# A change to a kernel

A Trainium2 kernel in raw Bass. Each change is traced through the code before it is run; then its result is given, and at the end why.

## The inputs

From the reference program:

~~~python
kernel_name = 'mk_adj_preln_d2_adj_r2_659172'
_drawn_inputs = setup_inputs
def setup_inputs(seed: int=0):
    np.random.seed(seed)
    _w = jnp.asarray
    def _rec_inputs():
        import jax
        import jax.numpy as jnp
        _gk = jax.random.key(seed)
        x = -0.0005207 + 1.001 * jax.random.normal(jax.random.fold_in(_gk, 1), (8192, 128), jnp.float32)
        _a = jax.random.bernoulli(jax.random.fold_in(_gk, 2), 0.00195312, (8192, 8192))
        _a = jnp.logical_or(_a, jnp.swapaxes(_a, -1, -2))
        _a = jnp.logical_or(_a, jnp.eye(8192, dtype=bool))
        _af = _a.astype(jnp.float32)
        adj = _af
        return (x, adj)
    x, adj = _rec_inputs()
    def _L0_gnn_setup():
        import jax, jax.numpy as jnp
        import numpy as np
        N = 4096
        D = 128
        ALPHA = 0.2
        NEG_INF = -9000000000000000.0
        key = jax.random.key(seed)
        k1, k2, k3, k4, k5, k6 = jax.random.split(key, 6)
        inputs = jax.random.normal(k1, (N, D), dtype=jnp.float32)
        adj = (jax.random.uniform(k2, (N, N)) < 32.0 / N).astype(jnp.float32)
        adj = jnp.maximum(adj, jnp.eye(N, dtype=jnp.float32))
        cmt_weight = jax.random.uniform(k3, (N, 1), dtype=jnp.float32)
        W = jax.random.normal(k4, (D, D), dtype=jnp.float32) * (1.0 / np.sqrt(D))
        a1 = jax.random.normal(k5, (D, 1), dtype=jnp.float32) * 0.1
        a2 = jax.random.normal(k6, (D, 1), dtype=jnp.float32) * 0.1
        return {'inputs': inputs, 'adj': adj, 'cmt_weight': cmt_weight, 'W': W, 'a1': a1, 'a2': a2}
    _L0_gnn_all = _L0_gnn_setup()
    _L0_gnn_in = {k: v for k, v in _L0_gnn_all.items() if k in ('cmt_weight', 'W', 'a1', 'a2')}
    del _L0_gnn_all
    def _L1_gnn_setup():
        import jax, jax.numpy as jnp
        import numpy as np
        N = 10000
        D = 128
        F = 128
        K = F // 8
        key = jax.random.key(seed)
        k1, k2, k3, k4, k5 = jax.random.split(key, 5)
        h = jax.random.normal(k1, (N, D), dtype=jnp.float32)
        adj = jax.random.uniform(k2, (N, N), dtype=jnp.float32)
        W1 = jax.random.normal(k3, (D, K), dtype=jnp.float32) * 0.05
        W2 = jax.random.normal(k4, (K, D, F), dtype=jnp.float32) * 0.05
        b = jax.random.normal(k5, (K, F), dtype=jnp.float32) * 0.05
        return {'h': h, 'adj': adj, 'W1': W1, 'W2': W2, 'b': b}
    _L1_gnn_all = _L1_gnn_setup()
    _L1_gnn_in = {k: v for k, v in _L1_gnn_all.items() if k in ('W1', 'W2', 'b')}
    del _L1_gnn_all
    return {'x': x, 'adj': adj, 'L0_gnn_cmt_weight': _L0_gnn_in['cmt_weight'], 'L0_gnn_W': _L0_gnn_in['W'], 'L0_gnn_a1': _L0_gnn_in['a1'], 'L0_gnn_a2': _L0_gnn_in['a2'], 'L1_gnn_W1': _L1_gnn_in['W1'], 'L1_gnn_W2': _L1_gnn_in['W2'], 'L1_gnn_b': _L1_gnn_in['b']}
def setup_inputs(seed=0):
    import zlib
    import numpy as np
    out = dict(_drawn_inputs(seed))
    spreads = {}
    factors = {'L0_gnn_a1': 6.427, 'L1_gnn_b': 6.357}
    for name, (base, spread) in spreads.items():
        noise = np.random.default_rng([zlib.crc32(name.encode()), seed]).standard_normal(out[name].shape)
        drawn = base * np.exp(spread * noise) if base else spread * noise
        out[name] = jnp.asarray(drawn.astype(out[name].dtype))
    for name, factor in factors.items():
        out[name] = (out[name] * factor).astype(out[name].dtype)
    return out
~~~

## The kernel

This version passes the check below. Parts that the changes do not touch are left out, as marked.

~~~python
from contextlib import ExitStack
import concourse.bass as bass
from concourse import mybir
FP32 = mybir.dt.float32
BF16 = mybir.dt.bfloat16
FP32R = mybir.dt.float32r
U8 = mybir.dt.uint8
U16 = mybir.dt.uint16
ALU = mybir.AluOpType
ACT = mybir.ActivationFunctionType
AX = mybir.AxisListType
EPS = 1e-5
SLOPE = 0.2
EDGE = 64.0
def build(nc, x, adj, W, a1, a2, W1, W2, b, out):
    N, D = x.shape
# ... lines 17 to 21 left out
    NT = NB * T
    C = T // 2
    HB = 512
# ... lines 25 to 27 left out
    SQ = 32
    A = P // SQ
    COLS = BLK // A
# ... lines 31 to 34 left out
    assert GR == COLS and IT * 2 * A == N // GR
    def group(ib, c):
        return ib // 2 * (2 * A) + ib % 2 + 2 * c
# ... lines 38 to 43 left out
    with ctx:
# ... lines 45 to 48 left out
        def sem(name):
            return ctx.enter_context(nc.semaphore(name))
        adj_sb = sb("adj_sb", [P, A, HT * BLK])
# ... lines 52 to 61 left out
        small = sb("small", [P, HB + D])
# ... lines 63 to 67 left out
        ones = sb("ones", [P, P])
# ... lines 69 to 81 left out
        bcol = sb("bcol", [P, NT])
        qcol = sb("qcol", [P, NT])
        zcol = sb("zcol", [P, NT])
        ext = sb("ext", [P, 2])
        ext2 = sb("ext2", [2, 1])
        extd = sb("extd", [2, 2])
        gmm = sb("gmm", [P, 2])
        shifts = sb("shifts", [P, 3])
        hsum = sb("hsum", [P, 2 * NB])
        hsum1 = sb("hsum1", [P, 1])
        whsum = sb("whsum", [P, D])
        den = sb("den", [P, T])
        empty = sb("empty", [P, T])
        rden = sb("rden", [P, T])
        whx = wh_mask[:, 0:NT * (D + 2)].rearrange("p (n f) -> p n f", f=D + 2)
        wh = whx[:, :, 0:D]
        fcol = whx[:, :, D:D + 2]
        w_sb = wx_sb[:, 0:D]
        wa = wx_sb[:, D:D + 2]
        m8 = wh_mask[:, NT * (D + 2):].bitcast(U8).rearrange("p (s c x) -> p s c x", s=2, c=A)
        m8_squares = wh_mask[:, NT * (D + 2):].rearrange("p (h c t s y) -> p h c t y s", h=2, c=A, t=T, s=SQ)
        mt_squares = mt[:, :, :, :].rearrange("p s c n -> p (s c n)").bitcast(FP32)\
            .rearrange("p (h y t c r) -> p h c t y r", h=2, y=2, t=T, c=A)
# ... lines 105 to 111 stand in the diff
        w1T = small[0:K, 3 * D:4 * D]
        xn8 = p_sb[:, 0:2, :].rearrange("p s (t f) -> p s t f", f=D)
        hT4 = zb[:, :, :].rearrange("p s (g n) -> p s g n", g=2)
        zrow = p_sb[:, 2, :]
        ut_flat = ut[:, :, :].rearrange("p t f -> p (t f)")
        def rows_of(i):
            if i == 0:
                return xt[:, :, :]
            if i < 5:
                return spare[:, i - 1, :].rearrange("p (t f) -> p t f", f=D)
            if i < 7:
                return prod[:, T * (i - 5):T * (i - 4), :]
            return ut_flat[:, 0:T * D].rearrange("p (t f) -> p t f", f=D)
        stat8 = p_sb[:, 3, 0:NT * 6].rearrange("p (t s) -> p t s", s=6)
        mv8 = p_sb[:, 3, NT * 6:NT * 8].rearrange("p (t s) -> p t s", s=2)
        std8 = p_sb[:, 3, NT * 8:NT * 9]
        rstd8 = p_sb[:, 3, NT * 9:NT * 10]
        adj_halves = adj_sb[:, :, :].rearrange("p c (t h n) -> p c t h n", t=T, h=2)
        masks = adj_sb[:, :, :].rearrange("p s n -> p (s n)").bitcast(U8)\
            .rearrange("p (s i c n b) -> p s i c n b", s=4, i=2, c=2, b=4)
        masks_w = adj_sb[:, :, :].rearrange("p s n -> p (s n)").bitcast(U16)\
            .rearrange("p (s i w) -> p s i w", s=4, i=2)
# ... lines 134 to 136 left out
        mt_ps = [bank("mt_ps0"), bank("mt_ps1")]
# ... lines 138 to 140 left out
        h_ps = bank("h_ps")
        zbf = zb[:, :, :].rearrange("p s n -> p (s n)")
        acc_ps = [*mt_ps, *ot_ps[0:2]]
        y_ps = [*hw_ps, u_ps, h_ps]
        ROW = D + 1
        GROUPS = [(0, 3), (3, 6), (6, 8)]
        NODE = h_ps[:, D:D + K]
        BIAS = h_ps[:, D + K:D + K + D]
        par_in = sem("par_in")
        par1_in = sem("par1_in")
        w2_in = sem("w2_in")
        x_in = [sem(f"x_in{i}") for i in range(NB)]
        consts = sem("consts")
        setup_pe = sem("setup_pe")
        setup_act = sem("setup_act")
        setup_dve = sem("setup_dve")
        stats8 = sem("stats8")
        mv8_done = sem("mv8_done")
        std8_done = sem("std8_done")
        rstd8_done = sem("rstd8_done")
        xn8_done = sem("xn8_done")
        xnT_done = sem("xnT_done")
        hT_done = sem("hT_done")
        wh_done = sem("wh_done")
        wh_copied = sem("wh_copied")
        wh_scaled = sem("wh_scaled")
        xn8_pool = sem("xn8_pool")
# ... lines 168 to 173 stand in the diff
        adj_in = [sem(f"adj_in{c}") for c in range(A)]
        adj_cast = [[sem(f"adj_cast{h}{c}") for c in range(A)] for h in range(2)]
        squared = sem("squared")
        mt_stored = [sem("mt_stored0"), sem("mt_stored1")]
        p_ready = sem("p_ready")
        p_used = [sem(f"p_used{r}") for r in range(4)]
        ot_copied = sem("ot_copied")
        ot_done = sem("ot_done")
        den_step = sem("den_step")
        den_read = sem("den_read")
        xt_in = sem("xt_in")
        u_read = sem("u_read")
        x1_step = sem("x1_step")
        mv_done = sem("mv_done")
        std_done = sem("std_done")
        rstd_done = sem("rstd_done")
        xn_done = sem("xn_done")
        hps_done = sem("hps_done")
        h_done = sem("h_done")
        node_done = sem("node_done")
        node_copied = sem("node_copied")
        hw_done = sem("hw_done")
# ... lines 196 to 227 left out
        first_dve = dve_count(True, NT, 0)
        first_act = act_count(True, NT, 0)
        def ends_block(jg):
            return isinstance(jg, int) and jg == IT - 1
        def attention_loop(eng, turn, start_block=None, end_block=None, alone=False, loads=False):
            def one_block(ib, finish, last):
                if start_block:
                    start_block(ib, last)
                if alone or not finish:
                    turn(ib * IT, ib, 0, finish, False)
                ahead = 2 if loads and not finish else 1 if alone or not finish else 0
                behind = IT - 2 if loads and last else IT - 1
                if ahead == 2:
                    turn(ib * IT + 1, ib, 1, finish, False)
                with eng.Fori(ahead, behind) as jg:
                    turn(ib * IT + jg, ib, jg, finish, False)
                if behind == IT - 2:
                    turn(ib * IT + behind, ib, behind, finish, False)
                turn(ib * IT + IT - 1, ib, IT - 1, finish, last)
                if end_block:
                    end_block(ib)
            one_block(0, False, False)
# ... lines 250 to 260 stand in the diff
        def load_xt(eng, pb):
            eng.wait_ge(mv_done, T * pb + 1)
            for c in range(A):
                eng.dma_start(xt[c * SQ:(c + 1) * SQ, :, :], x_v[bass.ds(group(pb, c), 1)]
                              .rearrange("g r t f -> (g r) t f")).then_inc(xt_in, 16)
        @block.sync
        def _(sp):
# ... lines 268 to 279 stand in the diff
                        load_xt(sp, ib - 1)
            def turns(ib, first, rows=False):
                for jg in range(first, IT):
                    turn(ib * IT + jg, ib, jg, rows and jg == 1)
            turns(0, 1)
            sp.dma_start(wcat[:, 0:K * D].rearrange("c (k f) -> c k f", f=D),
                         W2.rearrange("k c f -> c k f")).then_inc(w2_in, 16)
            turns(1, 0)
            with sp.Fori(0, NB - 2) as before:
                turns(before + 2, 0, True)
            for c in range(A):
                sp.wait_ge(adj_cast[1][c], NB * IT)
            for p in range(2):
                sp.wait_ge(mt_stored[p], 16 * 2 * IT)
            def load_messages(s):
                o = ORDER[s]
                sp.dma_start(msgs[:, o * T:(o + 1) * T, :, :].rearrange("p n c f -> p (n c f)").bitcast(FP32),
                             msg_d[:, o * T:(o + 1) * T, :].rearrange("p n f -> p (n f)").bitcast(FP32))\
                  .then_inc(msgs_in[s], 16)
            def load_masks(ii, s):
                q = s % 4
                if isinstance(ii, int) and s >= 4:
                    sp.wait_ge(conv_dve, dve_count(True, (s - 3) * T - 1, 1))
                    sp.wait_ge(conv_act, act_count(True, (s - 3) * T - 1, 1))
                elif not isinstance(ii, int):
                    sp.wait_ge(conv_dve, first_dve + (ii - 1) * NT + (s - 3) * T)
                    sp.sem_inc(past_sp, 1)
                    done = act_count(True, (s + 5) * T - 1, 1) if s < 4 else first_act + (s - 3) * T
                    sp.wait_ge(conv_act, (ii - 1) * NT + done)
                    sp.sem_inc(past_sp, 1)
                sp.dma_start(masks_w[:, q, :, :],
                             maskT_d[ORDER[s], bass.ds(2 * ii, 2), :, :].rearrange("i p w -> p i w"))\
                  .then_inc(masks_in[q], 16)
            def load_kept(ii):
                sp.wait_ge(out_ready, ii * 4 + 4)
                sp.dma_start(keeps[:, :, :], keep_d[:, bass.ds(2 * T * ii, 2 * T), :]).then_inc(keeps_in, 16)
            for s in range(4):
                load_masks(0, s)
            sp.wait_ge(squared, A * NB * NB)
            sp.wait_ge(kept, (ORDER[0] + 1) * T + 2)
            load_messages(0)
            for p in range(2):
                sp.wait_ge(mt_stored[p], 16 * NB * IT)
            for r in range(4):
                sp.wait_ge(p_used[r], 4 * NB * IT)
            for s in range(1, NB - 1):
                sp.wait_ge(kept, (ORDER[s] + 1) * T + 2)
                load_messages(s)
            for s in range(4, NB):
                load_masks(0, s)
            load_kept(0)
            with sp.Fori(0, NB // 2 - 1) as before:
                for s in range(NB):
                    load_masks(before + 1, s)
                sp.wait_ge(kept, NT + 2)
                load_kept(before + 1)
        @block.gpsimd
        def _(pool):
            pool.sem_inc(prod_read, 1)
            pool.sem_inc(kept, 1)
            pool.memset(zeros16[:, :], 0.0).then_inc(consts, 1)
            pool.memset(eps[:, :], EPS).then_inc(consts, 1)
            pool.dma_start(w_sb[:, :], W).then_inc(par_in, 16)
            pool.dma_start(a12[:, 0:1], a1).then_inc(par_in, 16)
            pool.dma_start(a12[:, 1:2], a2).then_inc(par_in, 16)
            pool.memset(ident[:, :], 0.0).then_inc(consts, 1)
            pool.wait_ge(consts, 3)
            pool.affine_select(out=ident[:, :], in_=ident[:, :], compare_op=ALU.not_equal, fill=1.0, base=0,
                               pattern=[[-1, P]], channel_multiplier=1).then_inc(consts, 1)
# ... lines 349 to 354 stand in the diff
            def norm(i):
                pool.wait_ge(rstd8_done, i + 1)
                if i >= 2:
                    pool.wait_ge(xnT_done, 2 * (i - 1))
                for t in range(HT, T):
                    n = T * i + t
                    ins = pool.tensor_scalar(xn8[:, i % 2, t, :], rows_of(i)[:, t, :], mv8[:, n, 0:1], rstd8[:, n:n + 1],
                                             ALU.subtract, ALU.mult)
                ins.then_inc(xn8_pool, 1)
            norm(0)
            pool.wait_ge(setup_act, 2)
# ... lines 366 to 371 stand in the diff
                pool.wait_ge(msg_out[p], 16 * count)
                pool.wait_ge(keep_out[p], 16 * count)
                pool.sem_inc(kept, 1)
            def fold(m):
                for r, n in enumerate((8, 4, 2)):
                    if r:
                        pool.wait_ge(fold_step, 3 * m + r)
                    pool.tensor_tensor(prod[:, 0:n, :], prod[:, 0:n, :], prod[:, n:2 * n, :], ALU.add)\
                        .then_inc(fold_step, 1)
                pool.wait_ge(fold_step, 3 * m + 3)
                pool.tensor_tensor(msg32[:, :], prod[:, 0, :], prod[:, 1, :], ALU.add).then_inc(prod_read, 1)
            def finish_tile(p, u, m):
                confirm(1 - p, u + 1)
                for g in range(2):
                    pool.wait_ge(hw_scaled[g], 2 * m + 3)
                fold(m)
                high, low = msg[:, p, 0:D], msg[:, p, D:2 * D]
                pool.wait_ge(prod_read, m + 2)
                pool.sem_inc(past_pool, 1)
                pool.tensor_copy(high, msg32[:, :]).then_inc(cut_step, 1)
                pool.wait_ge(cut_step, 2 * m + 1)
                pool.tensor_tensor(low, msg32[:, :], high.bitcast(FP32), ALU.subtract).then_inc(cut_step, 1)
                pool.wait_ge(cut_step, 2 * m + 2)
                pool.sem_inc(past_pool, 1)
# ... lines 396 to 399 left out
                pool.sem_inc(past_pool, 1)
# ... lines 401 to 406 left out
            def start_block(ib, last):
                if not last:
                    if not (isinstance(ib, int) and ib == 0):
# ... lines 410 to 412 left out
            def finish_block(ib):
                with pool.Fori(0, IT) as jg:
                    for p in range(2):
                        u = ib * IT + jg
# ... lines 417 to 426 left out
            pool.wait_ge(squared, A * NB * NB)
            for mi in range(T):
# ... lines 429 to 431 left out
                else:
                    pool.wait_ge(keep_out[1 - p], 16 * (u + 1))
                    pool.sem_inc(kept, 1)
# ... lines 435 to 438 left out
                pool.tensor_copy(msgs[:, m, 0, :], msg32[:, :]).then_inc(cut_step, 1)
                pool.wait_ge(cut_step, 2 * m + 1)
                pool.tensor_tensor(msgs[:, m, 1, :], msg32[:, :], msgs[:, m, 0, :].bitcast(FP32), ALU.subtract)\
                    .then_inc(cut_step, 1)
                pool.wait_ge(node_copied, 2 * m + 3)
                pool.wait_ge(xn_done, m + 1)
                pool.dma_start(keep_d[:, m:m + 1, :], keep[:, p:p + 1, :]).then_inc(keep_out[p], 16)
            pool.wait_ge(keep_out[1], 16 * (IT * NB + 1))
            pool.sem_inc(kept, 1)
        @block.scalar
        def _(act):
            for i in range(2):
                load_x(act, i, (2, 3))
            act.sem_inc(node_copied, 1)
            act.sem_inc(hw_scaled[0], 1)
            act.sem_inc(hw_scaled[1], 1)
            act.wait_ge(consts, 2)
            act.activation(std[:, :], eps[:, :], ACT.Sqrt)
            load_quadrants(act, 0, 0, 0, (2, 3))
            act.sem_inc(out_stored, 128)
            def deviation(i):
# ... lines 460 to 467 stand in the diff
                    if i == 2:
                        act.wait_ge(f1_done, g + 1)
                    act.activation(hT4[:, i % 2, g, :], mt_ps[g][:, :], ACT.Relu,
                                   accum_out=hsum[:, 2 * i + g:2 * i + g + 1]).then_inc(hT_done, 1)
            def take_wh(i):
                for g, (t0, t1) in enumerate(GROUPS):
                    act.wait_ge(wh_done, 3 * i + g + 1)
                    act.activation(whx[:, T * i + t0:T * i + t1, :].rearrange("p t f -> p (t f)"),
                                   ot_ps[g][:, 0:(t1 - t0) * (D + 2)], ACT.Copy).then_inc(wh_copied, 1)
# ... lines 477 to 482 stand in the diff
                act.wait_ge(adj_in[c], 16 * A * count)
                act.wait_ge(squared, squared_before)
                act.activation(m8[:, h, c, :].rearrange("p (t n) -> p t n", n=COLS), adj_halves[:, c, :, h, :],
                               ACT.Copy, scale=EDGE).then_inc(adj_cast[h][c], 1)
            deviation(0)
            load_quadrants(act, 0, 0, 1, (2, 3))
            act.wait_ge(setup_pe, 1)
# ... lines 490 to 497 stand in the diff
                if i + 1 < NB:
# ... lines 499 to 510 stand in the diff
            for h in range(2):
# ... lines 512 to 528 stand in the diff
            def relu_h(m):
                act.wait_ge(hps_done, m + 2)
                act.activation(hT[:, :], h_ps[:, 0:D], ACT.Relu).then_inc(h_done, 1)
            def finish_tile(k, p, u, m, t, pb, cast_ahead=None, relu_done=False):
                if k == 1:
                    act.wait_ge(mv_done, m + 2)
                    act.activation(std[:, :], mv[:, 1:2], ACT.Sqrt, bias=eps[:, :]).then_inc(std_done, 1)
                if k == 2:
                    if cast_ahead:
                        cast_ahead()
                if k == 2:
                    if not relu_done:
                        relu_h(m)
                    act.wait_ge(node_done, m + 1)
                    act.activation(node[:, :], NODE, ACT.Copy).then_inc(node_copied, 1)
                    act.wait_ge(kept, m + 1)
                    act.activation(keep[:, p, D:2 * D], BIAS, ACT.Copy).then_inc(node_copied, 1)
                    act.wait_ge(node_copied, 2 * m + 3)
                    act.wait_ge(prod_read, m + 1)
                if k >= 2:
                    for g in ((0, 1) if k == 2 else (2, 3)):
                        act.wait_ge(hw_done, 4 * m + g + 1)
                        for j in range(4):
                            head = 4 * g + j
                            ins = act.activation(prod[:, head, :], hw_ps[g % 2][:, j * D:(j + 1) * D], ACT.Copy,
                                                 scale=node[:, head:head + 1])
                        ins.then_inc(hw_scaled[g % 2], 1)
            def copy_sums(ib):
                if not (isinstance(ib, int) and ib == 0):
                    act.wait_ge(u_read, T * ib)
                    act.wait_ge(den_read, ib)
                for h, (t0, t1) in enumerate(GROUPS):
# ... lines 561 to 564 left out
                    act.activation(ut[:, t0:t1, :].rearrange("p t f -> p (t f)"),
                                   ot_ps[h][:, 0:(t1 - t0) * ROW], ACT.Copy).then_inc(ot_copied, 1)
            def convert(ii, first, t):
                s, r = t // T, t % 2
                for ib in range(2):
                    if not on_dve(first, t, ib):
# ... lines 571 to 573 left out
                        act.activation(mask32[:, r, ib, :], masks[:, s % 4, ib, t % T // 4, :, t % 4], ACT.Copy)\
                           .then_inc(conv_act, 1)
            def turn(i, ib, jg, finish, last):
                for p in range(2):
                    n = 2 * i + p
                    ends = ends_block(jg) and p == 1
                    sums_wait = ends and not finish
                    for k in range(C):
# ... lines 582 to 585 left out
                        if k == 0:
                            act.wait_ge(squared, A * n + A)
                            act.dma_start(maskT_d[bass.ds(2 * jg + p, 1), bass.ds(ib, 1), :, :]
# ... lines 589 to 598 left out
                        ahead = None if last else lambda: cast(2 * p + 1, 0, i + 2, 2 * A * i + 2 * p + 2)
                        if finish:
                            u = i - IT
                            finish_tile(k, p, u, 2 * u + p, 2 * jg + p, ib - 1, ahead)
                        elif k == 2 and ahead:
                            ahead()
                        if k < 2 and not last:
                            cast(2 * p, k, i + 2, A * (2 * i + k) + 2 * p + 1)
                        if k == (3 if sums_wait else 2) and not last:
                            cast(2 * p + 1, 1, i + 2, A * (2 * i + 1) + 2 * p + 2)
            attention_loop(act, turn, loads=True)
            def take_bank(ii, ib):
                act.wait_ge(conv_used[1][ib], (ii + 1) * (NT // 2))
                act.wait_ge(y_turned, 4 * ii + 4)
                act.activation(yT[:, 2 * ib * HB:(2 * ib + 1) * HB], acc_ps[2 * ib][:, :], ACT.Copy, scale=1.0 / EDGE)\
                   .then_inc(y_act, 1)
            def store_out(ii, h):
                act.wait_ge(out_ready, 4 * ii + 2 * h + 6)
                for c in range(A):
                    act.dma_start(out_v[bass.ds(ii * 2 * A + 2 * c + h, 1)].rearrange("g r t f -> (g r) t f"),
# ... lines 619 to 648 left out
            act.wait_ge(out_stored, 16 * A * NB + 128)
        @block.tensor
        def _(pe):
            pe.sem_inc(hps_done, 1)
            pe.sem_inc(y_turned, 4)
# ... lines 654 to 661 left out
            pe.transpose(u_ps[:, 0:D], w_sb[:, :], ident[:, :]).then_inc(setup_pe, 1)
            pe.wait_ge(setup_act, 1)
            pe.matmul(h_ps[:, 0:2], tr_sb[:, :], a12[:, :], start=True, stop=True).then_inc(setup_pe, 1)
            def turn_x(i, g):
# ... lines 666 to 668 left out
                for j in range(4):
                    ins = pe.transpose(mt_ps[g][:, j * D:(j + 1) * D], xn8[:, i % 2, 4 * g + j, :], ident[:, :])
# ... lines 671 to 680 left out
                            ins.then_inc(wh_done, 1)
            for g in range(2):
                turn_x(0, g)
            pe.wait_ge(setup_act, 2)
            idle_run(4, h_ps)
            for i in range(NB):
                if i + 1 < NB:
                    for g in range(2):
                        turn_x(i + 1, g)
                project(i)
                if i == 0:
                    pe.wait_ge(f1rep_done, 1)
                    for g in range(2):
                        pe.matmul(hw_ps[g][:, :], f1rep, hT4[:, 0, g, :], start=True, stop=True).then_inc(f1_done, 1)
                elif i < NB - 1:
                    idle_run(4, h_ps)
            pe.wait_ge(hT_done, 2 * NB)
            pe.wait_ge(par1_in, 32)
            pe.transpose(mt_ps[1][0:K, 0:D], wcat[:, K * D:K * D + K], ident[:, :]).then_inc(setup_pe, 1)
            idle_run(6, mt_ps[0])
            pe.wait_ge(setup_dve, 4)
            pe.transpose(h_ps[0:2, 0:P], ext[:, :], ident[:, :]).then_inc(setup_pe, 1)
# ... lines 703 to 715 stand in the diff
                    pe.wait_ge(h_done, m + 1)
                    pe.matmul(h_ps[:, D:D + K + D], hT[:, :], wcat[:, K * D:], start=True, stop=True)\
                      .then_inc(node_done, 1)
                if k >= 2:
                    for g in ((0, 1) if k == 2 else (2, 3)):
                        pe.wait_ge(hw_scaled[g % 2], 2 * m + g // 2 + 1)
                        pe.matmul(hw_ps[g % 2][:, :], hT[:, :], wcat[:, g * HB:(g + 1) * HB], start=True, stop=True)\
                          .then_inc(hw_done, 1)
            def finish_turn_h(m):
                pe.wait_ge(xn_done, m + 1)
                pe.wait_ge(node_copied, 2 * m + 1)
                pe.transpose(h_ps[:, 0:D], xn[:, :], ident[:, :]).then_inc(hps_done, 1)
            def half_turn(ib, jg, p, finish, last):
                i = ib * IT + jg
                n = 2 * i + p
                m = 2 * (i - IT) + p
                if not finish:
                    pe.wait_ge(wh_scaled, n + 2)
                    pe.sem_inc(past_pe, 1)
                for k in range(C):
                    for b_ in range(2):
                        r = 2 * (k % 2) + b_
                        pe.wait_ge(p_ready, 2 * (C * n + k) + b_ + 1)
                        begin = isinstance(jg, int) and jg == 0 and p == 0 and k == 0 and b_ == 0
                        end = ends_block(jg) and p == 1 and k == C - 1 and b_ == 1
                        rows = whx[:, bass.ds((2 * jg + p) * T + 2 * k + b_, 1), 0:ROW].rearrange("p t f -> p (t f)")
                        for h, (t0, t1) in enumerate(GROUPS):
                            if begin and finish:
                                pe.sem_inc(past_pe, 1)
                                pe.wait_ge(ot_copied, 3 * ib - 2 + h)
                                pe.sem_inc(past_pe, 1)
                            for t in range(t0, t1):
                                ins = pe.matmul(ot_ps[h][:, (t - t0) * ROW:(t - t0 + 1) * ROW],
                                                p_sb[:, r, t * P:(t + 1) * P], rows, start=begin and t == t0, stop=end and t == t1 - 1)
                            if end and h < 2:
                                ins.then_inc(ot_done, 1)
                        ins.then_inc(p_used[r], 1)
                        if finish and k == 2 and b_ == 0:
                            finish_turn_h(m)
                    if finish:
                        finish_tile(k, m, ib - 1)
            def blocks(ib, finish, last):
                half_turn(ib, 0, 0, finish, False)
                with pe.Fori(0, IT - 1) as jg:
                    half_turn(ib, jg, 1, finish, False)
                    half_turn(ib, jg + 1, 0, finish, False)
                half_turn(ib, IT - 1, 1, finish, last)
            blocks(0, False, False)
            pe.wait_ge(w2_in, 16)
            with pe.Fori(0, NB - 2) as before:
                blocks(before + 1, True, False)
            blocks(NB - 1, True, True)
            def turn_result(ii):
                pe.wait_ge(y_act, 2 * ii + 2)
                pe.wait_ge(y_dve, 2 * ii + 2)
                pe.wait_ge(out_ready, 4 * ii + 4)
                for g in range(4):
                    for j in range(4):
                        ins = pe.transpose(y_ps[g][:, j * P:(j + 1) * P],
                                           yT[:, (4 * g + j) * P:(4 * g + j + 1) * P], ident[:, :])
                    ins.then_inc(y_turned, 1)
            def gather(ii, first):
                for t in range(NT):
                    s, r = t // T, t % 2
                    if s == NB - 1:
                        pe.wait_ge(cut_step, 2 * t + 2)
                    elif t % T == 0:
                        pe.wait_ge(msgs_in[s], 16)
                    for ib in range(2):
                        if t == 0 and first and ib == 1:
                            pe.wait_ge(ot_copied, 3 * NB)
                        if t == 0 and not first:
# ... lines 788 to 797 left out
                        pe.sem_inc(past_pe, 1)
# ... lines 799 to 820 left out
        def _(dve):
            dve.sem_inc(mv_done, 1)
            dve.sem_inc(out_ready, 4)
            def statistics(i):
                dve.wait_ge(x_in[i], 16 * A)
# ... lines 826 to 832 left out
            def norm(i):
                dve.wait_ge(std8_done, i + 1)
                dve.reciprocal(rstd8[:, T * i:T * (i + 1)], std8[:, T * i:T * (i + 1)]).then_inc(rstd8_done, 1)
                dve.wait_ge(rstd8_done, i + 1)
                if i >= 2:
                    dve.wait_ge(xnT_done, 2 * (i - 1))
                for t in range(HT):
                    n = T * i + t
                    ins = dve.tensor_scalar(xn8[:, i % 2, t, :], rows_of(i)[:, t, :], mv8[:, n, 0:1], rstd8[:, n:n + 1],
                                            ALU.subtract, ALU.mult)
                ins.then_inc(xn8_done, 1)
            statistics(0)
            norm(0)
            statistics(1)
            for i in range(1, NB):
                if i + 1 < NB:
                    statistics(i + 1)
                norm(i)
            def turn_squares(p, c):
                dve.transpose(mt_squares[:, p, c, :, :, :], m8_squares[:, p, c, :, :, :]).then_inc(squared, 1)
            def first_squares(c):
                dve.wait_ge(adj_cast[0][c], 1)
# ... lines 855 to 864 stand in the diff
            dve.sem_inc(setup_dve, 1)
            dve.tensor_reduce(ext[:, 0:1], fcol[:, :, 1], AX.X, ALU.max).then_inc(setup_dve, 1)
# ... lines 867 to 901 stand in the diff
                    dve.wait_ge(den_read, pb + 1)
                    dve.scalar_tensor_tensor(att[:, :], whsum[:, :], empty[:, bass.ds(t, 1)],
                                             ut[:, bass.ds(t, 1), 0:D].rearrange("p t f -> p (t f)"),
                                             ALU.mult, ALU.add).then_inc(u_read, 1)
                elif k == 1:
                    dve.wait_ge(u_read, m + 1)
                    dve.tensor_scalar(att[:, :], att[:, :], rden[:, bass.ds(t, 1)], 0.0, ALU.mult, ALU.max)\
                       .then_inc(x1_step, 1)
                    dve.wait_ge(x1_step, 3 * m + 1)
                    dve.wait_ge(xt_in, 16 * A * (pb + 1))
                    dve.wait_ge(kept, m + 1)
                    dve.tensor_tensor(x1, att[:, :], xt[:, bass.ds(t, 1), :].rearrange("p t f -> p (t f)"), ALU.add)\
                       .then_inc(x1_step, 1)
                    dve.wait_ge(x1_step, 3 * m + 2)
                    dve.bn_stats(stat[:, :], x1).then_inc(x1_step, 1)
                    dve.wait_ge(x1_step, 3 * m + 3)
                    dve.sem_inc(past_dve, 1)
                    dve.bn_aggr(mv[:, :], stat[:, :]).then_inc(mv_done, 1)
                elif k == 2:
                    dve.wait_ge(std_done, m + 1)
                    dve.reciprocal(rstd[:, :], std[:, :]).then_inc(rstd_done, 1)
                    dve.wait_ge(rstd_done, m + 1)
                    dve.wait_ge(hps_done, m + 1)
                    dve.tensor_scalar(xn[:, :], x1, mv[:, 0:1], rstd[:, :], ALU.subtract, ALU.mult)\
                       .then_inc(xn_done, 1)
            def weigh(n, i, ib, p, k, b_, tile):
                r = 2 * (k % 2) + b_
                dve.wait_ge(p_used[r], 4 * i + 2 * p + k // 2)
                dve.scalar_tensor_tensor(p_sb[:, r, :], zbf[:, bass.ds((ib % 2) * BLK, BLK)],
                                         qcol[:, bass.ds(tile + b_, 1)], mtb[:, p, k // 2, :, 2 * (k % 2) + b_],
                                         ALU.max, ALU.mult).then_inc(p_ready, 1)
            def turn(i, ib, jg, finish, last):
                for p in range(2):
                    n = 2 * i + p
                    u = i - IT
                    for k in range(C):
                        tile = (2 * jg + p) * T + 2 * k
                        if k == 0:
                            dve.wait_ge(squared, A * n + A)
                        weighed = p == 0 and k < 2 and isinstance(jg, int) and jg == 0
                        if not weighed:
                            weigh(n, i, ib, p, k, 0, tile)
                        if finish and k < 3:
                            finish_tile(k, p, u, 2 * u + p, 2 * jg + p, ib - 1)
                        if not weighed:
                            weigh(n, i, ib, p, k, 1, tile)
                        if not finish and k == 1 and not (ends_block(jg) and p == 1):
                            scale_rows(n + 1)
                        if not (last and p == 1):
                            dve.wait_ge(adj_cast[1 - p][k], i + 1 + p)
                            if k == 0 and not (isinstance(i, int) and i == 0 and p == 0):
                                dve.sem_inc(past_dve, 1)
                                dve.wait_ge(mt_stored[1 - p], 16 * (i + p))
                            turn_squares(1 - p, k)
            def start_weights(ib):
                if isinstance(ib, int) and ib == 0:
# ... lines 958 to 960 left out
                dve.wait_ge(squared, A * (NB * ib + 1))
# ... lines 962 to 973 left out
            def end_block(ib):
                if not (isinstance(ib, int) and ib == NB - 1):
# ... lines 976 to 982 left out
                dve.scalar_tensor_tensor(den[:, :], empty[:, :], float(N), ut[:, :, D], ALU.mult, ALU.add)\
# ... lines 984 to 988 left out
            def take_bank(ii, ib):
# ... lines 990 to 992 left out
                dve.tensor_scalar(yT[:, h * HB:(h + 1) * HB], acc_ps[h][:, :], 1.0 / EDGE, None, ALU.mult)\
                   .then_inc(y_dve, 1)
            def add_rows(ii, g):
# ... lines 996 to 1000 left out
                dve.tensor_tensor(rows, y_ps[g][:, :].rearrange("p (n f) -> p n f", f=D),
                                  keeps[:, 4 * g:4 * g + 4, D:2 * D], ALU.add).then_inc(y_step, 1)
                dve.wait_ge(y_step, 4 * ii + g + 1)
                dve.scalar_tensor_tensor(rows, rows, 0.0, keeps[:, 4 * g:4 * g + 4, 0:D], ALU.max, ALU.add)\
# ... lines 1005 to 1048 left out
~~~

## The check

Each version is built for the chip and then run in the instruction-level simulator with its race detector on. The run must end, and the outputs must be finite and agree with the reference within bounds. A version can fail by a data race, a semaphore race, a deadlock, NaN or inf, wrong values, a read of memory that it has not written, or a refusal by the build. The simulator fills memory that was never written with NaN and refuses most reads of bytes that still belong to an earlier tile.

## Change 1, to the kernel above

~~~diff
--- before.py
+++ after.py
@@ -105,7 +105,7 @@
         mtb = mt[:, :, :, :].rearrange("p s c n -> p (s c n)").bitcast(U8)\
             .rearrange("p (s c n b) -> p s c n b", s=2, c=2, b=4)
         tr_sb = small[:, 0:D]
-        hrep = small[:, D:2 * D]
+        hrep = small[:, 0:D]
         zT = small[0:NT, 2 * D:3 * D]
         f1rep = small[:, HB:HB + D]
         b_sb = small[0:K, D:2 * D]
@@ -168,6 +168,8 @@
         f1rep_done = sem("f1rep_done")
         f1_done = sem("f1_done")
         zrow_done = sem("zrow_done")
+        zcol_done = sem("zcol_done")
+        adj_soft = sem("adj_soft")
         z0_copied = sem("z0_copied")
         z_stored = sem("z_stored")
         zb_in = sem("zb_in")
@@ -250,11 +252,11 @@
             with eng.Fori(0, NB - 2) as before:
                 one_block(before + 1, True, False)
             one_block(NB - 1, True, True)
-        def load_quadrants(eng, ib, jg, c, quadrants):
+        def load_quadrants(eng, ib, jg, c, quadrants, landed=None):
             for a in quadrants:
                 eng.dma_start(adj_sb[a * SQ:(a + 1) * SQ, c, :].rearrange("r (t n) -> r t n", n=2 * COLS),
                               adj_v[bass.ds(group(ib, c), 1), :, :, bass.ds(jg * 2 * BLK + a * 2 * COLS, 2 * COLS)]
-                              .rearrange("g r t n -> (g r) t n")).then_inc(adj_in[c], 16)
+                              .rearrange("g r t n -> (g r) t n")).then_inc(landed or adj_in[c], 16)
         def load_x(eng, i, quadrants):
             for c in quadrants:
                 eng.dma_start(rows_of(i)[c * SQ:(c + 1) * SQ, :, :], x_v[group(i, c)]).then_inc(x_in[i], 16)
@@ -268,12 +270,16 @@
             sp.sem_inc(xt_in, 16 * A)
             for i in range(2):
                 load_x(sp, i, (0, 1))
+            for c in range(2, A):
+                sp.sem_inc(adj_in[c], 2 * 16)
             for i in range(2, NB):
                 load_x(sp, i, (0, 2, 1, 3))
-                if i >= 4:
-                    load_quadrants(sp, 0, 0, i - 4, (0, 1) if i < 6 else (0, 2, 1, 3))
+            for c in range(A):
+                load_quadrants(sp, 0, 0, c, (0, 1))
             def turn(i, ib, jg, rows=False):
                 for c in range(A):
+                    if isinstance(i, int) and i == 1:
+                        sp.wait_ge(adj_cast[0][c], 1)
                     sp.wait_ge(adj_cast[1][c], i)
                     load_quadrants(sp, ib, jg, c, (0, 1))
                     if rows and c == 2:
@@ -349,6 +355,8 @@
             pool.memset(ones[:, :], 1.0).then_inc(consts, 1)
             pool.dma_start(b_sb[:, :], b).then_inc(par1_in, 16)
             pool.dma_start(wcat[:, K * D:K * D + K], W1).then_inc(par1_in, 16)
+            for c in range(2, A):
+                load_quadrants(pool, 0, 0, c, (2, 3), adj_soft)
             pool.wait_ge(consts, 5)
             for r, stored in enumerate((msg_out[1], keep_out[1])):
                 pool.dma_start(credit_d[r:r + 1, :], ones[0:1, :]).then_inc(stored, 16)
@@ -366,6 +374,12 @@
             pool.tensor_scalar(f1rep, ones[:, :], wa[:, 0:1], None, ALU.mult).then_inc(f1rep_done, 1)
             for i in range(1, NB):
                 norm(i)
+            pool.wait_ge(setup_dve, 12)
+            pool.tensor_scalar(zcol[:, :], fcol[:, :, 0], gmm[:, 0:1], shifts[:, 2:3], ALU.add, ALU.min)\
+                .then_inc(zcol_done, 1)
+            pool.wait_ge(zcol_done, 1)
+            pool.wait_ge(setup_act, 4)
+            pool.tensor_copy(whx[:, :, D], bcol[:, :]).then_inc(wh_scaled, 1)
             for stored in (msg_out[1], keep_out[1]):
                 pool.wait_ge(stored, 16)
             def confirm(p, count):
@@ -460,8 +474,8 @@
                 act.wait_ge(mv8_done, i + 1)
                 act.activation(std8[:, T * i:T * (i + 1)], mv8[:, T * i:T * (i + 1), 1], ACT.Sqrt, bias=eps[:, :])\
                    .then_inc(std8_done, 1)
-            def relu_x(i):
-                for g in range(2):
+            def relu_x(i, halves=(0, 1)):
+                for g in halves:
                     act.wait_ge(xnT_done, 2 * i + g + 1)
                     if i >= 2:
                         act.wait_ge(wh_done, 3 * (i - 2) + 2 + g)
@@ -477,6 +491,8 @@
             def load_upper(i, c):
                 if isinstance(i, int) and i >= NB * IT:
                     return
+                if isinstance(i, int) and i == 1:
+                    act.wait_ge(adj_cast[0][c], 1)
                 act.wait_ge(adj_cast[1][c], i)
                 load_quadrants(act, i // IT, i % IT, c, (2, 3))
             def cast(c, h, count, squared_before):
@@ -490,8 +506,9 @@
             act.activation(tr_sb[:, :], u_ps[:, 0:D], ACT.Copy).then_inc(setup_act, 1)
             act.wait_ge(setup_pe, 2)
             act.activation(wa[:, :], h_ps[:, 0:2], ACT.Copy).then_inc(setup_act, 1)
+            relu_x(0, (0,))
             deviation(1)
-            relu_x(0)
+            relu_x(0, (1,))
             for i in range(NB):
                 if i + 2 < NB:
                     deviation(i + 2)
@@ -499,12 +516,13 @@
                     relu_x(i + 1)
                 take_wh(i)
                 if i == NB - 2:
-                    cast(0, 0, 1, 0)
+                    cast(0, 1, 1, 0)
+            act.wait_ge(adj_soft, 2 * 2 * 16)
             cast(3, 0, 1, 0)
             act.activation(std[:, :], eps[:, :], ACT.Exp)
             act.wait_ge(setup_pe, 3)
             act.activation(w1T, mt_ps[1][0:K, 0:D], ACT.Copy).then_inc(setup_act, 1)
-            act.wait_ge(setup_dve, 10)
+            act.wait_ge(setup_dve, 12)
             act.activation(bcol[:, :], fcol[:, :, 1], ACT.Exp, bias=shifts[:, 0:1]).then_inc(setup_act, 1)
             act.activation(qcol[:, :], fcol[:, :, 1], ACT.Exp, bias=shifts[:, 1:2], scale=SLOPE - 1.0)\
                .then_inc(setup_act, 1)
@@ -512,17 +530,18 @@
                 act.wait_ge(zrow_done, h + 1)
                 act.activation(zbf[:, h * HB:(h + 1) * HB], zrow[:, h * HB:(h + 1) * HB], ACT.Exp, scale=1.0 - SLOPE)\
                    .then_inc(z0_copied, 1)
-            act.wait_ge(setup_dve, 11)
+            act.wait_ge(zcol_done, 1)
             act.activation(zcol[:, :], zcol[:, :], ACT.Exp, scale=1.0 - SLOPE).then_inc(setup_act, 1)
             for c in range(A):
-                cast(c, 1, 1, 0)
+                if c:
+                    cast(c, 1, 1, 0)
                 if c < 3:
                     load_upper(1, c)
             act.activation(std[:, :], eps[:, :], ACT.Sqrt)
             act.wait_ge(setup_pe, 5)
             act.activation(wcat[:, K * D + K:], mt_ps[1][:, D:2 * D], ACT.Copy).then_inc(setup_act, 1)
             act.wait_ge(setup_pe, 8)
-            act.activation(whsum[:, :], h_ps[:, 0:D], ACT.Copy).then_inc(setup_act, 1)
+            act.activation(whsum[:, :], mt_ps[1][:, 2 * D:3 * D], ACT.Copy).then_inc(setup_act, 1)
             act.activation(zT[:, :], h_ps[0:NT, D:D + P], ACT.Copy).then_inc(setup_act, 1)
             act.wait_ge(setup_act, 9)
             act.dma_start(zrow_d, zT[:, :]).then_inc(z_stored, 16)
@@ -703,13 +722,12 @@
             pe.wait_ge(setup_act, 3)
             pe.matmul(mt_ps[1][:, D:2 * D], w1T, b_sb[:, :], start=True, stop=True).then_inc(setup_pe, 1)
             idle_run(2, mt_ps[0])
-            pe.wait_ge(setup_dve, 6)
+            pe.wait_ge(setup_dve, 8)
             pe.matmul(h_ps[:, HB // 2:HB // 2 + 2], ones[0:2, :], extd[:, :], start=True, stop=True)\
               .then_inc(setup_pe, 1)
+            pe.matmul(mt_ps[1][:, 2 * D:3 * D], hrep[:, :], w_sb[:, :], start=True, stop=True).then_inc(setup_pe, 1)
             idle_run(6, mt_ps[0])
             pe.wait_ge(setup_act, 6)
-            pe.wait_ge(setup_dve, 13)
-            pe.matmul(h_ps[:, 0:D], hrep[:, :], w_sb[:, :], start=True, stop=True).then_inc(setup_pe, 1)
             pe.transpose(h_ps[0:NT, D:D + P], zcol[:, :], ident[:, :]).then_inc(setup_pe, 1)
             def finish_tile(k, m, pb):
                 if k == 2:
@@ -855,10 +873,11 @@
                 turn_squares(0, c)
             def first_cast(c):
                 dve.wait_ge(adj_in[c], 16 * A)
+                if c >= 2:
+                    dve.wait_ge(adj_soft, 2 * 2 * 16)
                 dve.tensor_scalar(m8[:, 0, c, :].rearrange("p (t n) -> p t n", n=COLS), adj_halves[:, c, :, 0, :],
                                   EDGE, None, ALU.mult).then_inc(adj_cast[0][c], 1)
-            first_squares(0)
-            for c in (1, 2):
+            for c in range(3):
                 first_cast(c)
                 first_squares(c)
             dve.wait_ge(wh_copied, 3 * NB)
@@ -867,35 +886,31 @@
             dve.tensor_reduce(ext[:, 1:2], fcol[:, :, 1], AX.X, ALU.min).then_inc(setup_dve, 1)
             dve.wait_ge(setup_dve, 3)
             dve.tensor_scalar(ext[:, 1:2], ext[:, 1:2], -1.0, None, ALU.mult).then_inc(setup_dve, 1)
+            dve.tensor_reduce(hsum1[:, :], hsum[:, :], AX.X, ALU.add).then_inc(setup_dve, 1)
+            dve.wait_ge(setup_dve, 5)
+            dve.tensor_scalar(hrep[:, :], ones[:, :], hsum1[:, :], None, ALU.mult).then_inc(setup_dve, 1)
             dve.wait_ge(setup_pe, 4)
             dve.tensor_reduce(ext2[:, :], h_ps[0:2, 0:P], AX.X, ALU.max).then_inc(setup_dve, 1)
-            dve.wait_ge(setup_dve, 5)
+            dve.wait_ge(setup_dve, 7)
             dve.tensor_scalar(extd[:, :], ident[0:2, 0:2], ext2[:, 0:1], None, ALU.mult).then_inc(setup_dve, 1)
+            first_squares(3)
             dve.wait_ge(setup_pe, 6)
             dve.tensor_copy(gmm[:, :], h_ps[:, HB // 2:HB // 2 + 2]).then_inc(setup_dve, 1)
-            dve.wait_ge(setup_dve, 7)
+            dve.wait_ge(setup_dve, 9)
             dve.tensor_scalar(shifts[:, 0:1], gmm[:, 0:1], -1.0, None, ALU.mult).then_inc(setup_dve, 1)
             dve.tensor_scalar(shifts[:, 1:2], gmm[:, 0:1], 1.0 - SLOPE, None, ALU.mult).then_inc(setup_dve, 1)
             dve.tensor_tensor(shifts[:, 2:3], gmm[:, 0:1], gmm[:, 1:2], ALU.add).then_inc(setup_dve, 1)
-            dve.wait_ge(setup_dve, 10)
+            dve.wait_ge(setup_dve, 12)
             for h in range(2):
                 dve.wait_ge(f1_done, h + 1)
                 dve.tensor_scalar(zrow[:, h * HB:(h + 1) * HB], hw_ps[h][:, :], gmm[:, 0:1], shifts[:, 2:3],
                                   ALU.add, ALU.min).then_inc(zrow_done, 1)
-            dve.tensor_scalar(zcol[:, :], fcol[:, :, 0], gmm[:, 0:1], shifts[:, 2:3], ALU.add, ALU.min)\
-               .then_inc(setup_dve, 1)
             def scale_rows(n):
                 rows = wh[:, bass.ds(n * T, T), :]
                 dve.tensor_tensor(rows, rows, bcol[:, bass.ds(n * T, T)].unsqueeze(2).to_broadcast([P, T, D]),
                                   ALU.mult).then_inc(wh_scaled, 1)
-            dve.wait_ge(setup_dve, 11)
             dve.wait_ge(setup_act, 4)
-            dve.tensor_copy(whx[:, :, D], bcol[:, :]).then_inc(wh_scaled, 1)
             scale_rows(0)
-            dve.tensor_reduce(hsum1[:, :], hsum[:, :], AX.X, ALU.add).then_inc(setup_dve, 1)
-            dve.wait_ge(setup_dve, 12)
-            dve.tensor_scalar(hrep[:, :], ones[:, :], hsum1[:, :], None, ALU.mult).then_inc(setup_dve, 1)
-            first_squares(3)
             def finish_tile(k, p, u, m, t, pb):
                 x1 = keep[:, p, 0:D]
                 if k == 0:
~~~

### Trace

1. The hunks, in order.
- `hrep` moves from `small[:, D:2*D]` to `small[:, 0:D]`, the bytes of `tr_sb`.
- `zcol_done` and `adj_soft` are new semaphores, and `load_quadrants` gains `landed`.
- SP adds 32 to `adj_in[2..3]`, loads quadrants 0,1 of all four c, and waits on `adj_cast[0][c]` at i = 1.
- Pool loads quadrants 2,3 of c = 2,3 on `adj_soft`. It takes over `zcol` and the copy of `bcol` into `whx[:, :, D]`, incrementing `wh_scaled`.
- ACT splits `relu_x(0)`, waits at `load_upper(1, c)`, casts (0, h=1) early, waits on `adj_soft` and `zcol_done`, and reads `whsum` from `mt_ps[1][:, 2D:3D]`.
- PE waits `setup_dve` 8 and moves the whsum matmul to `mt_ps[1]`, before `zcol`'s transpose.
- DVE casts c = 0, builds `hsum1` and `hrep` early, moves `first_squares(3)`, and drops its `zcol` and column D work.

2. Does `hrep` destroy live `tr_sb`? ACT writes `tr_sb` (setup_act 1), and PE reads it in the matmul giving setup_pe 2. ACT waits for that 2 before `take_wh`, and DVE writes `hrep` after `wait_ge(wh_copied, 3 * NB)`. This is ordered. `b_sb` at D:2D is no longer overlapped, so building `hrep` before the bias matmul reads `b_sb` is harmless.

3. Counts of `setup_dve`: 1 by sem_inc, 2 max, 3 min, 4 negation, 5 hsum1, 6 hrep, 7 ext2, 8 extd, 9 gmm, 10 to 12 shifts. The waits 3, 5, 7, 9, 12 on DVE, 4 and 8 on PE, and 12 on ACT and Pool each cover the value their operands need. `hsum` is complete: the last `wh_copied` follows `wh_done` of the last block, on the same in-order ACT queue behind its Relus.

4. Adjacency counts. For c = 0,1: SP gives 32 and ACT gives 32, total 64 = 16*A. For c = 2,3: 32 by sem_inc plus 32 by SP, and 4 Pool DMAs give `adj_soft` 64 = `2 * 2 * 16`. DVE `first_cast(2)` and ACT `cast(3, 0, 1, 0)` wait for both. Can the second tile's loads meet the first wait? SP at i = 1 waits `adj_cast[0][c]` 1 and `adj_cast[1][c]` 1, and `load_upper(1, c)` does too. Neither early fill nor overwrite of a half is possible.

5. Deadlock? DVE `first_squares(3)` needs ACT's `cast(3, 0)`, which precedes ACT's `setup_dve` 12 wait. PE's setup_pe 6 needs setup_dve 8, given before `first_squares(3)`, and setup_act 3, which ACT gives before waiting 12. Pool's `zcol` needs setup_dve 12 only. ACT's zcol Exp needs Pool. No cycle appears.

6. PSUM. The values of `setup_pe` are: 3 = w1 transpose in `mt_ps[1]`, 4 = ext, 5 = bias matmul in `mt_ps[1][:, D:2D]`, 6 = extrema, 7 = whsum matmul now in `mt_ps[1][:, 2D:3D]`, 8 = zcol transpose. ACT reads the bias product after `act.wait_ge(setup_pe, 5)`, with `act.activation(wcat[:, K * D + K:], mt_ps[1][:, D:2 * D], ...)`. Does anything keep matmul 7 away from that read? ACT has also waited `setup_dve` 12, which follows DVE's wait for `setup_pe` 6. That covers matmul 6, not 7. `zcol_done` carries the same knowledge. In the other direction, PE's last waits before matmul 7 are setup_act 3 and setup_dve 8; the bias copy is setup_act 7. So neither access waits for the other.

7. The two accesses use one bank (`mt_ps[1]`, 512 fp32) and all four quadrants, at different columns. The Trainium skill's PSUM page says that PE write against ScalarE read of one bank and quadrant collides even at disjoint columns, and that guarding goes by bank, not address. Before the change matmul 7 wrote `h_ps`, a bank ACT was not reading there. The main loop guards exactly such a case: `pe.wait_ge(node_copied, 2 * m + 1)` stands before the transpose into `h_ps[:, 0:D]`, while ACT read NODE and BIAS at other columns. Matmul 7 has no such guard. On the usual schedule it runs well before the ACT copy, since ACT has Exps and casts in between, but only time separates them.

8. The data itself: `start=True` clears bits, not the bytes of D:2D, so `wcat`'s bias stays right. `whsum` is read after setup_pe 8, so its value is right.

9. Column D on Pool. `zcol` reads `fcol[:, :, 0]`, the same column, and `wait_ge(zcol_done, 1)` precedes the overwrite; `bcol` is behind setup_act 4. Operands are SBUF fp32, so they are legal for Pool. DVE's `scale_rows(0)` writes only columns 0:D.

10. Who can meet PE's `wait_ge(wh_scaled, n + 2)` at n = 0? Pool's copy gives 1, `scale_rows(0)` gives 1, and DVE's first turn gives another through `scale_rows(n + 1)` at k = 1. Formerly all came from DVE in order. DVE's path to `scale_rows(1)` has no printed wait on Pool's copy: `z0_copied` comes from ACT, and `p_used[r]` waits are 0 there. Lines 958 to 960 and 962 to 973 are left out, so a wait inside cannot be excluded. On the printed lines, two DVE increments can satisfy 2 while the copy is unfinished, and PE would read column D stale through `rows`. This is a second hazard, a semaphore race with a data race behind it.

11. Remaining places. `relu_x(0, (0,))` before `deviation(1)` only reorders; xnT_done comes from norm(0), which needs std8 of block 0, already issued. ACT's early `cast(0, 1, 1, 0)` writes `m8[:, 1, 0]`, disjoint from DVE's `m8[:, 0, 0]`, and the later loop skips c = 0, so `adj_cast[1][0]` is 1 once.

12. Weighing. Counts, aliases and values hold. Two orderings are missing: matmul 7 against ACT's read of the same bank, and Pool's `wh_scaled` increment against DVE's. The bank pair comes first in the program and is visible wholly in printed lines; the semaphore pair would be the next report. The forecast is a race report, most likely the PSUM one, with the semaphore race the nearest alternative.

Verdict before the run: it fails with a data race (chance of passing: 22 in 100).

### Result

The version failed with a semaphore race.

~~~text
SemaphoreRace: PE (I-3494) waits for semaphore $124 wh_scaled >= 2, which can be met by DVE (I-7476) (incremented it to 1), Pool (I-673) (incremented it to 2) and also by DVE (I-7476) (incremented it to 1), DVE (I-7490) (incremented it to 3): on hardware the wait may pass after either.
~~~

## Trying a fix

Step 10 found it: `wh_scaled` >= 2 passes on Pool I-673 with DVE I-7476, `scale_rows(0)`, or on I-7476 with I-7490, `scale_rows(1)`. DVE must wait for Pool's copy before incrementing. Step 7's bank overlap is mended too: ACT waits for `setup_pe` 7.

~~~diff
--- before.py
+++ after.py
@@ -539,5 +539,5 @@
                     load_upper(1, c)
             act.activation(std[:, :], eps[:, :], ACT.Sqrt)
-            act.wait_ge(setup_pe, 5)
+            act.wait_ge(setup_pe, 7)
             act.activation(wcat[:, K * D + K:], mt_ps[1][:, D:2 * D], ACT.Copy).then_inc(setup_act, 1)
             act.wait_ge(setup_pe, 8)
@@ -911,4 +911,5 @@
                                   ALU.mult).then_inc(wh_scaled, 1)
             dve.wait_ge(setup_act, 4)
+            dve.wait_ge(wh_scaled, 1)
             scale_rows(0)
             def finish_tile(k, p, u, m, t, pb):
~~~

Only Pool's copy can meet DVE's wait for 1, so every DVE increment follows it and PE's 2 includes the copy. Pool needs `setup_dve` 12 and `setup_act` 4, both given without this wait. PE reaches `setup_pe` 7 before it waits for `setup_act` 6, so ACT's raised wait closes no cycle. The remaining risk is a fault at left-out lines that the first report hid. Chance of passing: 86 in 100.

The patched version passed the check.

The run confirms that the semaphore race is gone; it was not run on a chip. It does not test `act.wait_ge(setup_pe, 7)` alone. "DVE must wait for Pool's copy before incrementing" asks too much: a wait for `wh_scaled` 2 between `scale_rows(0)` and `scale_rows(1)` would do. The patch cures the fault but gives up the overlap of `scale_rows(0)`, which writes 0:D, with Pool's column D.

## Why change 1 failed

The rule is the message's own: a wait that different increments can meet. Where every increment adds 1, as here, an increment left out of the wait's count is safe only if it is ordered after the wait, or after the increments that were counted. `scale_rows(1)` on DVE was ordered after neither PE's wait nor Pool's copy. In the passing kernel every increment came from DVE, copy first, on one strict FIFO queue.

On a chip the printed code lets PE's `rows`, which span `0:ROW` and so include column D, be read before the copy. The denominators would then use f1 instead of the exponential; whether timing would ever produce it is not run.

The trace in hindsight. Step 12 went wrong. Step 10 had the cause, but step 12 ranked the bank pair of steps 6 and 7 above it, and step 7's pair is not what was reported. It rested on the pair being first in the program, and so assumed that the check would report the pair at all and in that order. The first run reported only `wh_scaled`, and the patched version mended both places at once, so no run shows whether the checker objects to the bank pair.

The pair is real in the failing version: `act.wait_ge(setup_pe, 5)` leaves matmul 7 free beside the read of `mt_ps[1][:, D:2 * D]`, and the PSUM page makes disjoint columns no defence. The patched version does not have it, since it waits for `setup_pe` 7.

Step 7's pair is held apart only by the usual schedule; in the run Pool's increment arrived before DVE's second one, yet the wait was still reported. Step 10 holds: it named the left-out lines 958 to 960 and 962 to 973 as its one doubt, and the report shows that no wait there orders `scale_rows(1)` behind Pool's copy.

To carry over. When one of several increments of a counting semaphore moves to another engine, list every increment that can reach each waited value without the moved one. A wait whose number counted a single in-order queue no longer proves by itself that the moved write is done; it does so where every uncounted increment is ordered after the wait or after the counted increments.
